# A change to a kernel

A Trainium2 kernel in raw Bass. Each change is traced through the code before it is run; then its result is given, and at the end why.

## The inputs

From the reference program:

~~~python
kernel_name = 'mk_sandwich_d1_jaxref_r4_2397e0'
~~~

The reference program's inputs, by name, type and shape:

~~~text
L0_attn_h_t: float32 [4, 2048, 512]
L0_attn_Wc: float32 [512, 128]
L0_attn_bc: float32 [128]
L0_attn_Wcq: float32 [128, 512]
L0_attn_bcq: float32 [512]
L0_attn_Wqr: float32 [128, 256]
L0_attn_bqr: float32 [256]
L0_attn_Wckv: float32 [512, 128]
L0_attn_bckv: float32 [128]
L0_attn_Wck: float32 [128, 512]
L0_attn_bck: float32 [512]
L0_attn_Wkr: float32 [512, 256]
L0_attn_bkr: float32 [256]
L0_attn_Wv: float32 [128, 512]
L0_attn_bv: float32 [512]
L0_attn_Wo: float32 [512, 512]
L0_attn_bo: float32 [512]
L0_ffn_gate_w: float32 [64, 512]
L0_ffn_gate_up_proj: float32 [64, 512, 384]
L0_ffn_down_proj: float32 [64, 192, 512]
L0_ffn_shared_gate_w: float32 [384, 512]
L0_ffn_shared_up_w: float32 [384, 512]
L0_ffn_shared_down_w: float32 [512, 384]
~~~

## The kernel

This version passes the check below. Parts that the changes do not touch are left out, as marked.

~~~python
from contextlib import ExitStack
import numpy as np
import concourse.bass as bass
from concourse import mybir
F32 = mybir.dt.float32
F32R = mybir.dt.float32r
BF16 = mybir.dt.bfloat16
I32 = mybir.dt.int32
U32 = mybir.dt.uint32
ALU = mybir.AluOpType
ACT = mybir.ActivationFunctionType
AX = mybir.AxisListType
P = 128
T = 4 * 2048
NT = T // P
D = 512
KD = D // P
H = 16
DH = 32
DR = 16
DQ = DH + DR
HS = 64
DC = 128
SCALE = 1.0 / float(np.sqrt(DQ))
E = 64
TOPK = 6
CAP = 128
I = 192
SI = 384
EPS = 1e-5
B4 = 4
NBLK = P // (2 * B4)
BIG = 1.0e30
PI = I // 2
NW = 4
G = 2
GU = SI + E // 2
C_ID, C_TRI, C_NEG, C_IOTA, C_ROW, C_TILE, C_MISS, C_END = np.cumsum([0, P, P, B4, P, 1, 1, 1]).tolist()
def constants():
    c = np.zeros((P, C_END), np.float32)
# ... lines 41 to 47 stand in the diff
    c[:, C_MISS] = P - T - p
    return c
class Count:
    def __init__(self, sem, per, total, n=1, place=0):
        self.sem, self.per, self.total, self.n, self.place = sem, per, total, n, place
    def at(self, t, k=None):
        k = self.per if k is None else k
        if not isinstance(t, int):
            return t * (self.per // self.n) + (k - self.place * self.per // self.n)
        m = (t - self.place) // self.n
        return min(max(m * self.per + k, 0) if m >= 0 else 0, self.total // self.n * self.per)
def settle(eng):
    eng.nop(nofuse=True)
def layer_kernel(nc, x, cst, w_lat, b_lat, w_q, b_q, w_ck, b_ck, w_v, b_v, w_o, b_o,
                 w_gu, w_sd, w_eg, w_ed, out):
    x1_d = nc.dram_tensor("x1_scratch", (T, D), F32).ap()
    xf_d = nc.dram_tensor("xf_scratch", (T + CAP, D + E), F32).ap()
# ... lines 65 to 71 stand in the diff
            return ctx.enter_context(nc.sbuf_tensor(name, shape, dt))
        with ExitStack() as early:
            wlat, wq, wck, wv = (early.enter_context(nc.sbuf_tensor(name, shape, F32R)) for name, shape in (
                ("wlat", [P, 2, KD, 512]), ("wq", [P, 2, 1, H * DQ]), ("wck", [P, 2, 1, D]), ("wv", [P, 2, 1, D])))
        w1 = sb("w1", [P, NW, KD, 2 * I])
        w2 = sb("w2", [P, NW, 2, D])
        w_in = [Count(ctx.enter_context(nc.semaphore(f"w_in{n}")), 32, E, NW, n) for n in range(NW)]
        w1_d = w_eg.rearrange("e (p c) n -> (e p) (c n)", c=KD)
        w2_d = w_ed.rearrange("e (p c) n -> (e p) (c n)", c=2)
        def load_expert(sp, e, place):
            a, b = ((w1_d[e * P:(e + 1) * P, :], w2_d[e * PI:(e + 1) * PI, :]) if isinstance(e, int) else
                    (w1_d[bass.ts(e, P), :], w2_d[bass.ts(e, PI), :]))
            sp.dma_start(w1[:, place].rearrange("p c n -> p (c n)"), a).then_inc(w_in[place].sem, 16)
            sp.dma_start(w2[0:PI, place].rearrange("p c n -> p (c n)"), b).then_inc(w_in[place].sem, 16)
        c = sb("c", [P, C_END])
        tri = sb("tri", [P, P], BF16)
        all_ranks = sb("all_ranks", [NT, E, P], BF16)
# ... lines 89 to 94 left out
def token_pipeline(nc, x, cst, w_lat, b_lat, w_q, b_q, w_ck, b_ck, w_v, b_v, w_o, b_o, w_gu,
                   x1_d, xf_d, h_d, acc_d, v_d, o_d, rank_d, wlat, wq, wck, wv, load_expert, c, tri, all_ranks, ranks_in):
    ctx = ExitStack()
    with ctx:
        def sb(name, shape, dt=F32):
            return ctx.enter_context(nc.sbuf_tensor(name, shape, dt))
        def sem(name):
            return ctx.enter_context(nc.semaphore(name))
        def count(name, per=1, n=1, place=0):
            return Count(sem(name), per, NT, n, place)
        bank = [ctx.enter_context(nc.psum_tensor(f"bank{n}", [P, 512], F32)) for n in range(2, 8)]
        score_ps = ctx.enter_context(nc.psum_tensor("score_ps", [P, 1024], F32))
        b2, b3, b4, b5, b6, b7 = (b[:] for b in bank)
        s0, s1 = score_ps[:, 0:512], score_ps[:, 512:1024]
        rank_ps = s1[0:E, 0:P]
# ... lines 110 to 112 left out
        wgu = sb("wgu", [P, 2, KD, 2 * GU], F32R)
        blat = sb("blat", [P, 512])
        bq = sb("bq", [P, H * DQ])
# ... lines 116 to 118 left out
        xin = sb("xin", [P, 2, D])
        xn = sb("xn", [P, D])
        xT = sb("xT", [P, 2, KD, P], F32R)
        lat = sb("lat", [P, 2 * DC])
        latT = sb("latT", [P, 2, 2, 2, P], F32R)
        q = sb("q", [P, H, HS])
        k = sb("k", [P, 2, H, HS])
        v = sb("v", [P, D])
# ... lines 127 to 134 stand in the diff
        oin = sb("oin", [P, D])
        oT = sb("oT", [P, 2, KD, P], F32R)
        y = sb("y", [P, D])
        yn = sb("yn", [P, D])
        xres = sb("xres", [P, D])
        x1 = sb("x1", [P, D])
        xf = sb("xf", [P, 2, D + E])
        xfT = sb("xfT", [P, 2, KD, P], F32R)
        th = sb("th", [P, 2, I])
# ... lines 144 to 155 left out
        lg = sb("lg", [P, E + 2])
        top = sb("top", [P, 8])
        rep = sb("rep", [P, 8])
        lgr = sb("lgr", [P, E + 2])
        ntop = sb("ntop", [P, 1])
        ex = sb("ex", [P, E])
        esum = sb("esum", [P, 1])
        erec = sb("erec", [P, 1])
        chosen = sb("chosen", [P, E], BF16)
# ... lines 165 to 184 left out
        x_in = [count(f"x_in{n}", 16, 2, n) for n in range(2)]
        xres_in = count("xres_in", 16)
# ... lines 187 to 193 stand in the diff
        xf_out = [count(f"xf_out{n}", 16, 2, n) for n in range(2)]
        rank_out = [count(f"rank_out{n}", 16, 2, n) for n in range(2)]
        pe_xT = count("pe_xT")
        pe_lat = count("pe_lat")
        pe_latT = count("pe_latT")
        pe_q = count("pe_q", 2)
        pe_k = count("pe_k")
        pe_v = count("pe_v")
        pe_qT = count("pe_qT", 2)
        pe_kT = count("pe_kT", 2)
# ... lines 204 to 208 left out
        pe_xfT = count("pe_xfT")
        pe_gu = count("pe_gu", 2)
        pe_rank = count("pe_rank")
        a_xT = count("a_xT")
        a_latT = count("a_latT")
        a_qT = count("a_qT", 8)
        a_kT = count("a_kT", 8)
        a_exp = count("a_exp", 2)
        a_pT = count("a_pT", 2)
        a_oT = count("a_oT")
        a_xfT = count("a_xfT")
        a_th = count("a_th", 2)
        a_gate = count("a_gate")
        a_rank = count("a_rank")
        d_ln = [count(f"d_ln{n}", 3) for n in range(3)]
        d_xT = count("d_xT")
        d_latT = count("d_latT")
        d_oT = count("d_oT")
        d_xfT = count("d_xfT")
        d_y = count("d_y")
        d_lat = count("d_lat", 2)
        d_q = count("d_q", 2)
# ... lines 231 to 233 left out
        d_pv = count("d_pv")
        d_h = count("d_h", 4)
        d_r = count("d_r", 9)
        g_rstd = [count(f"g_rstd{n}", 2) for n in range(3)]
        g_x1 = count("g_x1")
# ... lines 239 to 244 stand in the diff
            return not isinstance(t, int) or 0 <= t < NT
        def pipeline(eng, iteration):
            for i in range(FIRST, LOOP):
                iteration(i, i % 2)
            with eng.Fori(0, PAIRS) as r:
# ... lines 250 to 256 left out
        def _(sp):
# ... lines 258 to 260 left out
            for n, (stage, _, _, src) in enumerate(parts):
                if n in SPLIT_BEFORE:
                    sp.wait_ge(part_lo, SPLIT_BEFORE[n])
                sp.dma_start(stage, src).then_inc(part_in[n], 16)
                if n == KD - 1:
                    sp.dma_start(blat[:], b_lat.partition_broadcast(P)).then_inc(latent_bias_in, 16)
            def load_ranks(a, b):
                sp.dma_start(all_ranks[a:b].rearrange("n e t -> n (e t)"),
                             rank_d[a:b].rearrange("n e t -> n (e t)")).then_inc(ranks_in, 16)
            def iteration(i, par):
# ... lines 271 to 284 stand in the diff
                    sp.dma_start(xin[:, par, :], rows(x, i + 2)).then_inc(x_in[par].sem, 16)
                if isinstance(i, int) and i == FIRST:
# ... lines 287 to 290 left out
                if active(i - 4):
                    sp.wait_ge(g_x1.sem, g_x1.at(i - 4))
                    settle(sp)
                    sp.dma_start(rows(x1_d, i - 4), x1[:]).then_inc(x1_out.sem, 16)
                if active(i - 3):
                    sp.wait_ge(g_x1.sem, g_x1.at(i - 4))
                    settle(sp)
                    sp.dma_start(xres[:], rows(x, i - 3)).then_inc(xres_in.sem, 16)
                if active(i - 5):
                    for a in acc_d:
                        sp.dma_start(rows(a, i - 5), zero[:, 0:D]).then_inc(acc_out.sem, 16)
# ... lines 302 to 308 stand in the diff
                if active(i - 1):
                    sp.wait_ge(d_v.sem, d_v.at(i - 1))
# ... lines 311 to 313 left out
                    settle(sp)
                    sp.wait_ge(pe_pv.sem, pe_pv.at(i - 3))
                    settle(sp)
                    src = v_d[1 - par].rearrange("(cg b t) (j d) -> b (t j) cg d", cg=NBLK, b=2, j=H)
                    for b in range(2):
                        sp.dma_start(vbd[64 * b:64 * b + 64, 1 - par, :, b, :], src[b]).then_inc(v_in[1 - par].sem, 16)
                if active(i - 5):
                    sp.wait_ge(d_r.sem, d_r.at(i - 5))
                    settle(sp)
                    sp.dma_start(rows(xf_d, i - 5), xf[:, 1 - par, :]).then_inc(xf_out[1 - par].sem, 16)
                    sp.wait_ge(d_h.sem, d_h.at(i - 5))
                    settle(sp)
                    sp.dma_start(rows(h_d, i - 5), h[:]).then_inc(h_out.sem, 16)
                if isinstance(i, int) and i == NT + 2:
# ... lines 328 to 340 stand in the diff
            for n in range(2):
                sp.wait_ge(xf_out[n].sem, xf_out[n].at(NT - 2 + n))
            sp.wait_ge(scratch_init, 48)
        @block.tensor
        def _(pe):
            pe.wait_ge(consts_in, 16)
            pe.wait_ge(cast_done, 1)
            def transposes(dst, srcs, done):
                for n, s in enumerate(srcs):
                    last = nc.tensor.transpose(dst[0:s.shape[1], n * P:(n + 1) * P], s, ident)
                last.then_inc(done.sem, 1)
            def product(dst, lhs, rhs, low, t, done):
                for n, (a, b) in enumerate(zip(lhs, rhs)):
                    nc.tensor.matmul(dst, a[:, 0], b[:, 0], start=(n == 0), stop=False)
                    nc.tensor.matmul(dst, a[:, 0], b[:, 1], start=False, stop=False)
                pe.wait_ge(low.sem, low.at(t))
                for n, (a, b) in enumerate(zip(lhs, rhs)):
                    last = nc.tensor.matmul(dst, a[:, 1], b[:, 0], start=False, stop=(n == len(lhs) - 1))
                last.then_inc(done.sem, 1)
            def turn(src, done, n, dst):
                transposes(dst, [src[:, 2 * m:2 * m + 2, :].rearrange("p h d -> p (h d)")
                                 for m in range(4 * n, 4 * n + 4)], done)
            def scores():
                for blk in range(NBLK // 2):
                    four = (blk // 2) * 4 + blk % 2
                    for g, r in ((0, 0), (1, 1), (1, 0), (0, 1)):
                        c4 = four + 2 * g
# ... lines 368 to 383 stand in the diff
                    pe.wait_ge(part_lo, KD)
                if isinstance(i, int) and i == 1:
                    pe.wait_ge(part_lo, KD + 3)
                if isinstance(i, int) and i == 2:
                    pe.wait_ge(part_lo, len(parts))
# ... lines 389 to 399 stand in the diff
                    pe.wait_ge(a_qT.sem, a_qT.at(i - 2, 4))
# ... lines 401 to 420 stand in the diff
                    pe.wait_ge(a_pT.sem, a_pT.at(i - 3))
                    pe.wait_ge(a_rank.sem, a_rank.at(i - 6))
                    settle(pe)
                    scores().then_inc(pe_s.sem, 1)
                if active(i - 3):
# ... lines 426 to 448 stand in the diff
                    transposes(s0, [pr[:, n * P:(n + 1) * P] for n in range(4)], pe_pT)
                    pe.wait_ge(a_exp.sem, a_exp.at(i - 2, 2))
                    transposes(s1, [pr[:, n * P:(n + 1) * P] for n in range(4, 8)], pe_pT)
# ... lines 452 to 468 stand in the diff
                        for g in range(2):
                            last = nc.tensor.matmul(b4[64 * g:64 * g + 64, n * 64:n * 64 + 64],
                                                    probT[:, n, 64 * g:64 * g + 64],
# ... lines 472 to 477 stand in the diff
            def split(i):
                for n, (stage, w, m, _) in enumerate(parts):
# ... lines 480 to 482 left out
            def copy(dst, src, done):
                nc.scalar.copy(dst, src).then_inc(done.sem, 1)
            def iteration(i, par):
                def spread(dst, src, done, n):
                    for a in range(2):
                        sv = src[64 * a:64 * a + DQ, :].rearrange("p (m r c t) -> p r m c t", m=4, r=2, t=B4)
                        for r in range(2):
                            copy(dst[64 * r:64 * r + DQ, a, 4 * n:4 * n + 4], sv[:, r], done)
                if isinstance(i, int) and i == 0:
                    for dst, src in ((bq, b_q), (bck, b_ck), (bv, b_v), (bo, b_o)):
                        act.dma_start(dst[:], src.partition_broadcast(P)).then_inc(biases_in, 16)
                if isinstance(i, int) and i in PART_AT:
                    split(i)
                if isinstance(i, int) and i == 2:
                    act.wait_ge(part_lo, len(parts))
# ... lines 498 to 530 stand in the diff
                        pf = prob[:, n * NBLK // 2:(n + 1) * NBLK // 2].rearrange("p n t h -> p (n t h)")
                        nc.scalar.activation(pf, pf, ACT.Exp, scale=SCALE).then_inc(a_exp.sem, 1)
                if active(i):
# ... lines 534 to 539 stand in the diff
                        act.wait_ge(pe_pT.sem, pe_pT.at(i - 2, n + 1))
                        copy(probT[:, 4 * n:4 * n + 4, :].rearrange("p k t -> p (k t)"), b, a_pT)
                if active(i + 1):
                    act.wait_ge(pe_xT.sem, pe_xT.at(i + 1))
                    act.wait_ge(pe_lat.sem, pe_lat.at(i))
                    copy(xT[:, 0].rearrange("p k t -> p (k t)"), b2, a_xT)
                if active(i - 5):
# ... lines 547 to 552 stand in the diff
            nc.vector.memset(zero[:], 0.0).then_inc(zeroed, 1)
# ... lines 554 to 556 left out
            nc.vector.memset(lg[:, E:E + 1], -1.0e38)
            nc.vector.memset(lg[:, E + 1:E + 2], -2.0e38)
            nc.vector.memset(rep[:, 6:7], -1.0e38)
            nc.vector.memset(rep[:, 7:8], -2.0e38).then_inc(zeroed, 1)
            dve.wait_ge(consts_in, 16)
            nc.vector.tensor_copy(tri[:], c[:, C_TRI:C_TRI + P]).then_inc(cast_done, 1)
# ... lines 563 to 570 left out
            def stats(n, src, t):
                nc.vector.bn_stats(st[n][:], src).then_inc(d_ln[n].sem, 1)
                dve.wait_ge(d_ln[n].sem, d_ln[n].at(t, 1))
                dve.wait_ge(g_rstd[n].sem, g_rstd[n].at(t - 1))
                settle(dve)
                nc.vector.bn_aggr(mv[n][:], st[n][:]).then_inc(d_ln[n].sem, 1)
            def normalise(n, dst, src, t):
                dve.wait_ge(g_rstd[n].sem, g_rstd[n].at(t))
                nc.vector.tensor_scalar(dst, src, mv[n][:, 0:1], rstd[n][:, 0:1], ALU.subtract,
                                        ALU.mult).then_inc(d_ln[n].sem, 1)
            def low_part(dst, src, done):
                nc.vector.tensor_tensor(dst[:, 1].rearrange("p k t -> p (k t)"), src,
                                        dst[:, 0].bitcast(F32).rearrange("p k t -> p (k t)"),
                                        ALU.subtract).then_inc(done.sem, 1)
            def gated(i, n, b):
                dve.wait_ge(a_th.sem, a_th.at(i - 5, n + 1))
                dve.wait_ge(h_out.sem, h_out.at(i - 6))
                nc.vector.scalar_tensor_tensor(th[:, n, :], th[:, n, :], 1.0, b[:, 0:I], ALU.add,
                                               ALU.mult).then_inc(d_h.sem, 1)
                if n == 0:
                    dve.wait_ge(a_gate.sem, a_gate.at(i - 6))
                    dve.wait_ge(d_r.sem, d_r.at(i - 6))
                nc.vector.tensor_copy(lg[:, n * 32:n * 32 + 32], b[:, 2 * I:GU]).then_inc(d_r.sem, 1)
                dve.wait_ge(d_h.sem, d_h.at(i - 5, 2 * n + 1))
                nc.vector.scalar_tensor_tensor(h[:, n * I:(n + 1) * I], th[:, n, :], 0.5, b[:, I:2 * I], ALU.mult,
                                               ALU.mult).then_inc(d_h.sem, 1)
            def iteration(i, par):
# ... lines 598 to 600 left out
                if active(i - 4):
                    dve.wait_ge(g_x1.sem, g_x1.at(i - 4))
                    stats(2, x1[:], i - 4)
                if isinstance(i, int) and i in PART_AT:
                    split(i)
                if isinstance(i, int) and i == 0:
                    dve.wait_ge(latent_bias_in, 16)
                if isinstance(i, int) and i == 1:
# ... lines 609 to 656 stand in the diff
                    nc.vector.tensor_tensor(smask4[:], smax4[:], neg, ALU.add).then_inc(d_s.sem, 1)
# ... lines 658 to 660 left out
                    nc.vector.tensor_tensor(sref[:], smax[:].unsqueeze(2).broadcast_to([P, NBLK, B4]), neg,
# ... lines 662 to 664 left out
                    for n in range(2):
# ... lines 666 to 690 stand in the diff
                if active(i - 1):
# ... lines 692 to 703 stand in the diff
                    dve.wait_ge(d_r.sem, d_r.at(i - 5, 8))
                    nc.vector.tensor_scalar(xf[:, 1 - par, D:D + E], ex[:], erec[:, 0:1], None, ALU.mult).then_inc(d_r.sem, 1)
                if active(i - 2):
# ... lines 707 to 712 stand in the diff
                if active(i - 2):
                    dve.wait_ge(pe_pv.sem, pe_pv.at(i - 2))
                    dve.wait_ge(o_out.sem, o_out.at(i - 3))
                    dve.wait_ge(d_s.sem, d_s.at(i - 2))
# ... lines 717 to 722 stand in the diff
            pool.wait_ge(zeroed, 2)
            def root(n, t):
                pool.wait_ge(d_ln[n].sem, d_ln[n].at(t, 2))
                settle(pool)
                nc.gpsimd.tensor_scalar(ve[n][:], mv[n][:, 1:2], EPS, None, ALU.add).then_inc(g_rstd[n].sem, 1)
# ... lines 728 to 745 left out
def experts_and_norm(nc, w1, w2, w_in, load_expert, xf_d, h_d, acc_d, x1_d, w_sd, out, c, tri, rank, ranks_in):
    with ExitStack() as ctx:
        def sb(name, shape, dt=F32):
            return ctx.enter_context(nc.sbuf_tensor(name, shape, dt))
        def count(name, per=1, n=1, place=0):
            return Count(ctx.enter_context(nc.semaphore(name)), per, E, n, place)
        rowsT_ps, hidT_ps, out_ps, ends_ps = (ctx.enter_context(nc.psum_tensor(f"e_ps{n}", [P, 512], F32))[:]
# ... lines 753 to 798 left out
        e_out = count("e_out")
# ... lines 800 to 836 left out
        def active(e):
            return not isinstance(e, int) or 0 <= e < E
# ... lines 839 to 846 left out
        def ring(eng, body):
            for u in range(NR):
                body(u, u)
            with eng.Fori(1, NG // NR - 1) as r:
# ... lines 851 to 854 left out
        def rows(ap, t):
# ... lines 856 to 866 stand in the diff
                sp.dma_start(res[:, u], rows(group(x1_d), g)).then_inc(res_in[u].sem, 16)
            def load_routed(g, u):
                for dst, a in zip((acc[:, u], acc2[u]), acc_d):
                    sp.dma_start(dst, rows(group(a[0:T, :]), g)).then_inc(acc_in[u].sem, 16)
            sp.dma_start(wsd_raw[:], w_sd.rearrange("(c p) n -> p c n", p=P)).then_inc(wsd_in, 16)
# ... lines 872 to 877 stand in the diff
                load_routed(u, u)
            def refill(g, u):
                if not isinstance(g, int) or g + NR < NG:
                    sp.wait_ge(p_hT.sem, p_hT.at(g * 2 + 1))
                    settle(sp)
# ... lines 883 to 966 left out
        def _(act):
            def iteration(j, place):
# ... lines 969 to 977 left out
                if active(j - 1):
                    act.wait_ge(e_out.sem, e_out.at(j - 1))
                    act.wait_ge(added[1 - par].sem, added[1 - par].at(j - 1 - NW))
                    nc.scalar.copy(eo[:, (place - 1) % NW, :], out_ps).then_inc(ea_out.sem, 1)
                if active(j):
# ... lines 983 to 989 stand in the diff
            def high_part(g, n):
# ... lines 991 to 993 left out
            def normalise(g, u):
                act.wait_ge(roots.sem, roots.at(g))
                settle(act)
                for n in range(G):
                    dst = acc[:, u, n * D:(n + 1) * D]
                    nc.scalar.activation(dst, dst, ACT.Identity, bias=shift[:, u % 2, n:n + 1],
                                         scale=rstd[:, u % 2, n:n + 1]).then_inc(a_norm.sem, 1)
# ... lines 1001 to 1020 left out
        def _(dve):
# ... lines 1022 to 1032 left out
            def iteration(j, place):
# ... lines 1034 to 1056 left out
                if active(j + 4):
# ... lines 1058 to 1067 left out
                    nc.vector.tensor_reduce(tin[:], at[:, 0:P], AX.X, ALU.add).then_inc(ed_idx.sem, 1)
                    dve.wait_ge(ed_idx.sem, ed_idx.at(j + 4, 4))
                    nc.vector.scalar_tensor_tensor(column(idx[:], j + 4), at[:, P:P + 1], tin[:, 0:1], miss[:], ALU.add,
                                                   ALU.add).then_inc(ed_idx.sem, 1)
                if active(j + 5):
                    dve.wait_ge(e_find.sem, e_find.at(j + 4))
                    nc.vector.tensor_scalar(sel[:], iota[0:NT], column(first[:], j + 5), None,
                                            ALU.is_ge).then_inc(ed_sel.sem, 1)
                    dve.wait_ge(ed_sel.sem, ed_sel.at(j + 5, 1))
# ... lines 1077 to 1083 stand in the diff
            def low_part(g, n):
                dve.wait_ge(s_hT.sem, s_hT.at(g * 2 + n))
                nc.vector.tensor_tensor(hT[:, n, 1].rearrange("p k t -> p (k t)"), hT_ps[n][:, 0:SI],
                                        hT[:, n, 0].bitcast(F32).rearrange("p k t -> p (k t)"),
                                        ALU.subtract).then_inc(v_hT.sem, 1)
# ... lines 1089 to 1163 left out
    at, ff = (lambda n: a["L0_attn_" + n]), (lambda n: a["L0_ffn_" + n])
# ... lines 1165 to 1184 left out
~~~

## The check

Each version is built for the chip and then run in the instruction-level simulator with its race detector on. The run must end, and the outputs must be finite and agree with the reference within bounds. A version can fail by a data race, a semaphore race, a deadlock, NaN or inf, wrong values, a read of memory that it has not written, or a refusal by the build. The simulator fills memory that was never written with NaN and refuses most reads of bytes that still belong to an earlier tile. The race detector takes semaphore waits and drains, with what follows from them, as order. Queue order serves between TensorE's matmuls and transposes, except in the row-tile case below; on another engine it does not order a compute instruction's write after an earlier compute instruction's read, whatever the distance. It also counts as data races, when nothing orders them, two engines on one PSUM bank and 32-partition quadrant, reads included; two matmuls from different row tiles of one tiling mode into one bank and quadrant; and two Pool instructions in which different Q7 cores both read or both write the same 16 partitions, the cores being counted from each operand's start partition. A wait on an engine's compute instruction covers its earlier compute instructions. Most reads of SBUF or PSUM bytes last written under another tensor's name are refused, padding included.

## Change 1, to the kernel above

~~~diff
--- before.py
+++ after.py
@@ -41,7 +41,7 @@
     p = np.arange(P)
     c[:, C_ID:C_ID + P] = np.eye(P)
     c[:, C_TRI:C_TRI + P] = p[:, None] <= p[None, :]
-    c[:, C_NEG:C_NEG + B4] = np.where((p[:, None] // H) % B4 == np.arange(B4), 0.0, -BIG)
+    c[:, C_NEG:C_NEG + B4] = np.where(p[:, None] % B4 == np.arange(B4), 0.0, -BIG)
     c[:, C_IOTA:C_IOTA + P] = p[None, :]
     c[:, C_ROW] = p
     c[:, C_TILE] = P * p
@@ -65,7 +65,7 @@
     acc_d = [nc.dram_tensor(f"acc_scratch{n}", (T + CAP, D), F32).ap() for n in range(2)]
     h_d = nc.dram_tensor("h_scratch", (T, SI), F32).ap()
     v_d = nc.dram_tensor("v_scratch", (2, P, D), F32).ap()
-    o_d = nc.dram_tensor("o_scratch", (2, P, D), F32).ap()
+    o_d = nc.dram_tensor("o_scratch", (2, P // B4, B4 * D), F32).ap()
     rank_d = nc.dram_tensor("rank_scratch", (NT, E, P), BF16).ap()
     with ExitStack() as ctx:
         def sb(name, shape, dt=F32):
@@ -127,8 +127,8 @@
         vbd = sb("vbd", [P, 2, NBLK, 2, DH])
         qT_all = sb("qT", [P, P, H])
         kT_all = sb("kT", [P, P, H])
-        qT = qT_all[:, 0:P // 2, :]
-        kT = kT_all[:, 0:P // 2, :].rearrange("p (c x) y -> p c (x y)", x=B4).rearrange("p c (h t) -> p c h t", t=B4)
+        qT = qT_all[:, 0:P // 2, :].rearrange("p (c x) y -> p c (x y)", x=B4).rearrange("p c (h t) -> p c h t", t=B4)
+        kT = kT_all[:, 0:P // 2, :]
         prob = sb("prob", [P, NBLK, B4, H])
         probT = sb("probT", [P, 8, P])
         o = sb("o", [P, D])
@@ -187,7 +187,7 @@
         v_out = count("v_out", 16)
         v_in = [count(f"v_in{n}", 32, 2, n) for n in range(2)]
         o_out = count("o_out", 64)
-        o_in = count("o_in", 16)
+        o_in = count("o_in", 64)
         x1_out = count("x1_out", 16)
         h_out = count("h_out", 16)
         acc_out = count("acc_out", 32)
@@ -239,6 +239,7 @@
         block = ctx.enter_context(nc.Block())
         FIRST, LOOP, LAST = -2, 8, NT + 6
         REST = NT - 2
+        DIRECT = 8
         PAIRS = (REST - LOOP) // 2
         assert LOOP + 2 * PAIRS == REST
         def active(t):
@@ -271,14 +272,18 @@
                 if active(i - 3):
                     sp.wait_ge(d_pv.sem, d_pv.at(i - 3))
                     sp.wait_ge(o_in.sem, o_in.at(i - 5))
-                    dst = o_d[1 - par].rearrange("(c g b t) (h d) -> g b (t h) c d", c=8, g=2, b=2, h=H)
+                    dst = o_d[1 - par].rearrange("(c g b) (x d) -> g b x c d", c=8, g=2, b=2, d=DH)
                     src = o[:].rearrange("p (c b d) -> p b c d", c=8, b=2)
                     for g in range(2):
                         for b in range(2):
                             sp.dma_start(dst[g, b], src[64 * g:64 * g + 64, b]).then_inc(o_out.sem, 16)
                     sp.wait_ge(o_out.sem, o_out.at(i - 3))
+                    settle(sp)
                     sp.wait_ge(pe_oT.sem, pe_oT.at(i - 4))
-                    sp.dma_start(oin[:], o_d[1 - par]).then_inc(o_in.sem, 16)
+                    settle(sp)
+                    src = o_d[1 - par].rearrange("c (h t d) -> t c h d", t=B4, d=DH)
+                    for n in range(B4):
+                        sp.dma_start(oin[n:P:B4, :].rearrange("p (h d) -> p h d", d=DH), src[n]).then_inc(o_in.sem, 16)
                 if active(i + 2) and (not isinstance(i, int) or i >= 0):
                     sp.wait_ge(d_ln[0].sem, d_ln[0].at(i))
                     settle(sp)
@@ -302,7 +307,10 @@
                 if active(i - 6):
                     sp.wait_ge(a_rank.sem, a_rank.at(i - 6))
                     settle(sp)
-                    dst = rank_d[i - 6] if isinstance(i, int) else rank_d[bass.ds(i - 6, 1)].rearrange("o e t -> (o e) t")
+                    if isinstance(i, int) and i - 6 >= NT - DIRECT:
+                        dst = all_ranks[i - 6:i - 5]
+                    else:
+                        dst = rank_d[i - 6] if isinstance(i, int) else rank_d[bass.ds(i - 6, 1)].rearrange("o e t -> (o e) t")
                     sp.dma_start(dst, rank[:, par, :]).then_inc(rank_out[par].sem, 16)
                 if isinstance(i, int) and i == 1:
                     sp.wait_ge(zeroed, 3)
@@ -328,13 +336,13 @@
                     for n in range(2):
                         sp.wait_ge(rank_out[n].sem, rank_out[n].at(NT - 18 + n))
                     load_ranks(0, NT - 16)
-                    sp.wait_ge(pe_k.sem, pe_k.at(NT - 1))
-                    for e in range(NW):
-                        load_expert(sp, e, e)
+                if isinstance(i, int) and i == NT + 3:
+                    for n in range(2):
+                        sp.wait_ge(rank_out[n].sem, rank_out[n].at(NT - DIRECT - 2 + n))
+                    load_ranks(NT - 16, NT - DIRECT)
             pipeline(sp, iteration)
             for n in range(2):
                 sp.wait_ge(rank_out[n].sem, rank_out[n].at(NT - 2 + n))
-            load_ranks(NT - 16, NT)
             sp.wait_ge(acc_out.sem, acc_out.at(NT - 1))
             sp.wait_ge(x1_out.sem, x1_out.at(NT - 1))
             sp.wait_ge(h_out.sem, h_out.at(NT - 1))
@@ -368,16 +376,25 @@
                         part = slice(64 * r, 64 * r + DQ)
                         at = r * 512 + blk * 64
                         last = nc.tensor.matmul(score_ps[64 * g:64 * g + 64, at:at + 64],
-                                                qT[part, B4 * c4:B4 * c4 + B4, :].rearrange("p t h -> p (t h)"),
-                                                kT[part, c4].rearrange("p h t -> p t h"),
+                                                qT[part, c4].rearrange("p h t -> p (h t)"),
+                                                kT[part, B4 * c4:B4 * c4 + B4, :].rearrange("p t h -> p (t h)"),
                                                 start=True, stop=True)
                 return last
+            def high(dst, lhs, rhs):
+                for n, (a, b) in enumerate(zip(lhs, rhs)):
+                    nc.tensor.matmul(dst, a[:, 0], b[:, 0], start=(n == 0), stop=False)
+                    nc.tensor.matmul(dst, a[:, 0], b[:, 1], start=False, stop=False)
+            def low(dst, lhs, rhs, done):
+                for n, (a, b) in enumerate(zip(lhs, rhs)):
+                    last = nc.tensor.matmul(dst, a[:, 1], b[:, 0], start=False, stop=(n == len(lhs) - 1))
+                last.then_inc(done.sem, 1)
             def iteration(i, par):
+                latents = b5, [xT[:, :, n, :] for n in range(KD)], [wlat[:, :, n, :] for n in range(KD)]
+                normed = [xfT[:, :, n, :] for n in range(KD)]
                 if active(i - 2):
                     pe.wait_ge(d_q.sem, d_q.at(i - 2))
                     pe.wait_ge(d_latT.sem, d_latT.at(i - 1))
                     turn(q, pe_qT, 0, b3)
-                if active(i - 2):
                     pe.wait_ge(d_y.sem, d_y.at(i - 4))
                     turn(q, pe_qT, 1, b7)
                 if isinstance(i, int) and i == 0:
@@ -389,11 +406,7 @@
                 if active(i):
                     pe.wait_ge(a_xT.sem, a_xT.at(i))
                     pe.wait_ge(d_q.sem, d_q.at(i - 2))
-                    product(b5, [xT[:, :, n, :] for n in range(KD)], [wlat[:, :, n, :] for n in range(KD)], d_xT, i, pe_lat)
-                if active(i - 5):
-                    pe.wait_ge(d_ln[2].sem, d_ln[2].at(i - 5))
-                    pe.wait_ge(a_pT.sem, a_pT.at(i - 3, 1))
-                    transposes(s0, [xf[:, 1 - par, n * P:(n + 1) * P] for n in range(KD)], pe_xfT)
+                    high(*latents)
                 if active(i - 2):
                     pe.wait_ge(d_k.sem, d_k.at(i - 2))
                     pe.wait_ge(d_lat.sem, d_lat.at(i - 2))
@@ -401,20 +414,29 @@
                     turn(k[:, par], pe_kT, 0, b3)
                     pe.wait_ge(d_xT.sem, d_xT.at(i))
                     turn(k[:, par], pe_kT, 1, b2)
+                if active(i):
+                    pe.wait_ge(d_xT.sem, d_xT.at(i))
+                    low(*latents, pe_lat)
+                if active(i - 5):
+                    pe.wait_ge(d_ln[2].sem, d_ln[2].at(i - 5))
+                    pe.wait_ge(a_pT.sem, a_pT.at(i - 3, 1))
+                    transposes(s0, [xf[:, 1 - par, n * P:(n + 1) * P] for n in range(KD)], pe_xfT)
                 if active(i - 1):
                     pe.wait_ge(a_latT.sem, a_latT.at(i - 1))
                     pe.wait_ge(d_k.sem, d_k.at(i - 2))
                     product(b6, [latT[:, 1 - par, :, 1, :]], [wv[:, :, 0, :]], d_latT, i - 1, pe_v)
+                if active(i - 1):
+                    pe.wait_ge(d_pv.sem, d_pv.at(i - 3))
+                    for n, b in enumerate((b4, b5)):
+                        if n == 1:
+                            pe.wait_ge(d_lat.sem, d_lat.at(i))
+                        product(b[:, 0:8 * DQ], [latT[:, 1 - par, :, 0, :]], [wq[:, :, 0, n * 8 * DQ:(n + 1) * 8 * DQ]],
+                                d_latT, i - 1, pe_q)
                 if active(i - 5):
                     pe.wait_ge(a_xfT.sem, a_xfT.at(i - 5))
                     pe.wait_ge(a_qT.sem, a_qT.at(i - 2))
                     pe.wait_ge(d_y.sem, d_y.at(i - 4))
-                    product(b7[:, 0:GU], [xfT[:, :, n, :] for n in range(KD)], [wgu[:, :, n, 0:GU] for n in range(KD)],
-                            d_xfT, i - 5, pe_gu)
-                if active(i - 5):
-                    pe.wait_ge(d_pv.sem, d_pv.at(i - 3))
-                    product(b4[:, 0:GU], [xfT[:, :, n, :] for n in range(KD)], [wgu[:, :, n, GU:] for n in range(KD)],
-                            d_xfT, i - 5, pe_gu)
+                    product(b7[:, 0:GU], normed, [wgu[:, :, n, 0:GU] for n in range(KD)], d_xfT, i - 5, pe_gu)
                 if active(i - 2):
                     pe.wait_ge(a_kT.sem, a_kT.at(i - 2))
                     pe.wait_ge(d_xfT.sem, d_xfT.at(i - 5))
@@ -426,23 +448,24 @@
                     pe.wait_ge(o_in.sem, o_in.at(i - 3))
                     pe.wait_ge(a_kT.sem, a_kT.at(i - 2, 4))
                     transposes(b3, [oin[:, n * P:(n + 1) * P] for n in range(KD)], pe_oT)
-                if active(i - 1):
-                    pe.wait_ge(d_h.sem, d_h.at(i - 5))
-                    pe.wait_ge(d_r.sem, d_r.at(i - 5, 2))
-                    for n, b in enumerate((b4, b5)):
-                        if n == 1:
-                            pe.wait_ge(d_lat.sem, d_lat.at(i))
-                        product(b[:, 0:8 * DQ], [latT[:, 1 - par, :, 0, :]], [wq[:, :, 0, n * 8 * DQ:(n + 1) * 8 * DQ]],
-                                d_latT, i - 1, pe_q)
+                if active(i - 5):
+                    pe.wait_ge(d_q.sem, d_q.at(i - 1, 1))
+                    pe.wait_ge(d_pv.sem, d_pv.at(i - 3))
+                    product(b4[:, 0:GU], normed, [wgu[:, :, n, GU:] for n in range(KD)], d_xfT, i - 5, pe_gu)
                 if active(i - 3):
                     pe.wait_ge(a_oT.sem, a_oT.at(i - 3))
+                    pe.wait_ge(a_qT.sem, a_qT.at(i - 2))
                     pe.wait_ge(d_h.sem, d_h.at(i - 5, 2))
-                    pe.wait_ge(d_r.sem, d_r.at(i - 5, 2))
+                    pe.wait_ge(d_r.sem, d_r.at(i - 5, 1))
                     product(b7, [oT[:, :, n, :] for n in range(KD)], [wo[:, :, n, :] for n in range(KD)], d_oT, i - 3, pe_wo)
                 if active(i):
                     pe.wait_ge(d_lat.sem, d_lat.at(i))
                     pe.wait_ge(d_oT.sem, d_oT.at(i - 3))
                     transposes(b3, [lat[:, n * P:(n + 1) * P] for n in range(2)], pe_latT)
+                if active(i + 1):
+                    pe.wait_ge(d_ln[0].sem, d_ln[0].at(i + 1))
+                    pe.wait_ge(a_kT.sem, a_kT.at(i - 2))
+                    transposes(b2, [xn[:, n * P:(n + 1) * P] for n in range(KD)], pe_xT)
                 if active(i - 2):
                     pe.wait_ge(a_exp.sem, a_exp.at(i - 2, 1))
                     pr = prob[:].rearrange("p n t h -> p (n t h)")
@@ -452,17 +475,11 @@
                 if active(i - 1):
                     pe.wait_ge(d_v.sem, d_v.at(i - 1))
                     product(b6, [latT[:, 1 - par, :, 1, :]], [wck[:, :, 0, :]], d_latT, i - 1, pe_k)
-                if active(i + 1):
-                    pe.wait_ge(d_ln[0].sem, d_ln[0].at(i + 1))
-                    pe.wait_ge(a_kT.sem, a_kT.at(i - 2))
-                    transposes(b2, [xn[:, n * P:(n + 1) * P] for n in range(KD)], pe_xT)
-                if active(i - 5):
-                    pe.wait_ge(d_r.sem, d_r.at(i - 5, 7))
-                    pe.wait_ge(a_pT.sem, a_pT.at(i - 2))
-                    nc.tensor.matmul(rank_ps, chosen[:], tri[:], start=True, stop=True).then_inc(pe_rank.sem, 1)
                 if active(i - 2):
                     pe.wait_ge(a_pT.sem, a_pT.at(i - 2))
                     pe.wait_ge(d_q.sem, d_q.at(i - 1, 1))
+                    pe.wait_ge(d_h.sem, d_h.at(i - 5))
+                    pe.wait_ge(d_r.sem, d_r.at(i - 5, 2))
                     pe.wait_ge(v_in[par].sem, v_in[par].at(i - 2))
                     settle(pe)
                     for n in range(8):
@@ -472,6 +489,10 @@
                                                     vbd[:, par, 2 * n + g].rearrange("p b d -> p (b d)"),
                                                     start=True, stop=True)
                     last.then_inc(pe_pv.sem, 1)
+                if active(i - 5):
+                    pe.wait_ge(d_r.sem, d_r.at(i - 5, 7))
+                    pe.wait_ge(a_pT.sem, a_pT.at(i - 2))
+                    nc.tensor.matmul(rank_ps, chosen[:], tri[:], start=True, stop=True).then_inc(pe_rank.sem, 1)
             pipeline(pe, iteration)
         @block.scalar
         def _(act):
@@ -498,33 +519,33 @@
                 if active(i - 2):
                     act.wait_ge(pe_s.sem, pe_s.at(i - 3))
                     act.wait_ge(pe_qT.sem, pe_qT.at(i - 2, 1))
-                    by_token = qT.rearrange("p (c t) (m a) -> p a m c t", t=B4, a=2)
-                    spread(by_token, b3, a_qT, 0)
+                    by_four = qT.rearrange("p c (m a) t -> p a m c t", a=2)
+                    spread(by_four, b3, a_qT, 0)
                     act.wait_ge(pe_qT.sem, pe_qT.at(i - 2, 2))
-                    spread(by_token, b7, a_qT, 1)
+                    spread(by_four, b7, a_qT, 1)
+                if active(i - 2):
+                    act.wait_ge(pe_kT.sem, pe_kT.at(i - 2, 1))
+                    by_token = kT.rearrange("p (c t) (m a) -> p a m c t", t=B4, a=2)
+                    spread(by_token, b3, a_kT, 0)
                 if active(i - 5):
                     act.wait_ge(pe_xfT.sem, pe_xfT.at(i - 5))
                     act.wait_ge(pe_gu.sem, pe_gu.at(i - 6))
                     copy(xfT[:, 0].rearrange("p k t -> p (k t)"), s0, a_xfT)
                 if active(i - 2):
-                    act.wait_ge(pe_kT.sem, pe_kT.at(i - 2, 1))
-                    by_four = kT.rearrange("p c (m a) t -> p a m c t", a=2)
-                    spread(by_four, b3, a_kT, 0)
                     act.wait_ge(pe_kT.sem, pe_kT.at(i - 2, 2))
-                    spread(by_four, b2, a_kT, 1)
-                if active(i - 5):
-                    for n, b in enumerate((b7, b4)):
-                        act.wait_ge(pe_gu.sem, pe_gu.at(i - 5, n + 1))
-                        act.wait_ge(d_h.sem, d_h.at(i - 6))
-                        nc.scalar.activation(th[:, n, :], b[:, 0:I], ACT.Tanh, scale=0.5).then_inc(a_th.sem, 1)
+                    spread(by_token, b2, a_kT, 1)
+                if active(i - 5):
+                    act.wait_ge(pe_gu.sem, pe_gu.at(i - 5, 1))
+                    act.wait_ge(d_h.sem, d_h.at(i - 6))
+                    nc.scalar.activation(th[:, 0, :], b7[:, 0:I], ACT.Tanh, scale=0.5).then_inc(a_th.sem, 1)
                 if active(i - 3):
                     act.wait_ge(pe_oT.sem, pe_oT.at(i - 3))
                     act.wait_ge(pe_wo.sem, pe_wo.at(i - 4))
                     copy(oT[:, 0].rearrange("p k t -> p (k t)"), b3, a_oT)
                 if active(i - 5):
-                    act.wait_ge(d_r.sem, d_r.at(i - 5, 4))
-                    nc.scalar.activation(ex[:], lg[:, 0:E], ACT.Exp, bias=ntop[:, 0:1],
-                                         accum_out=esum[:, 0:1]).then_inc(a_gate.sem, 1)
+                    act.wait_ge(pe_gu.sem, pe_gu.at(i - 5, 2))
+                    act.wait_ge(d_h.sem, d_h.at(i - 6))
+                    nc.scalar.activation(th[:, 1, :], b4[:, 0:I], ACT.Tanh, scale=0.5).then_inc(a_th.sem, 1)
                 if active(i - 2):
                     for n in range(2):
                         act.wait_ge(d_s.sem, d_s.at(i - 2, 6 + n))
@@ -534,6 +555,10 @@
                     act.wait_ge(pe_latT.sem, pe_latT.at(i))
                     act.wait_ge(pe_k.sem, pe_k.at(i - 2))
                     copy(latT[:, par, 0].rearrange("p k t -> p (k t)"), b3[:, 0:2 * P], a_latT)
+                if active(i - 5):
+                    act.wait_ge(d_r.sem, d_r.at(i - 5, 4))
+                    nc.scalar.activation(ex[:], lg[:, 0:E], ACT.Exp, bias=ntop[:, 0:1],
+                                         accum_out=esum[:, 0:1]).then_inc(a_gate.sem, 1)
                 if active(i - 2):
                     act.wait_ge(pe_pv.sem, pe_pv.at(i - 3))
                     for n, b in enumerate((s0, s1)):
@@ -547,6 +572,11 @@
                     act.wait_ge(pe_rank.sem, pe_rank.at(i - 5))
                     act.wait_ge(rank_out[1 - par].sem, rank_out[1 - par].at(i - 7))
                     copy(rank[:, 1 - par, :], rank_ps, a_rank)
+                if isinstance(i, int) and i == NT + 2:
+                    act.wait_ge(pe_k.sem, pe_k.at(NT - 1))
+                    settle(act)
+                    for e in range(NW):
+                        load_expert(act, e, e)
             pipeline(act, iteration)
         @block.vector
         def _(dve):
@@ -609,48 +639,42 @@
                     dve.wait_ge(biases_in, 16 * 4)
                 if active(i):
                     dve.wait_ge(pe_lat.sem, pe_lat.at(i))
-                    dve.wait_ge(pe_latT.sem, pe_latT.at(i - 1))
-                    nc.vector.tensor_tensor(lat[:], b5[:, 0:2 * DC], blat[:, 0:2 * DC], ALU.add).then_inc(d_lat.sem, 1)
-                if active(i - 5):
-                    dve.wait_ge(a_xfT.sem, a_xfT.at(i - 5))
-                    low_part(xfT, s0, d_xfT)
-                if active(i + 1):
-                    dve.wait_ge(pe_xT.sem, pe_xT.at(i))
-                    normalise(0, xn[:], xin[:, 1 - par, :], i + 1)
-                if active(i - 4):
-                    dve.wait_ge(xf_out[par].sem, xf_out[par].at(i - 6))
-                    normalise(2, xf[:, par, 0:D], x1[:], i - 4)
-                if active(i):
                     dve.wait_ge(pe_kT.sem, pe_kT.at(i - 2))
                     nc.vector.tensor_tensor(k[:, par, :, DH:DQ], b5[:, 2 * DC:].rearrange("p (h d) -> p h d", h=H),
                                             blat[:, 2 * DC:].rearrange("p (h d) -> p h d", h=H),
                                             ALU.add).then_inc(d_lat.sem, 1)
+                if active(i):
+                    dve.wait_ge(pe_lat.sem, pe_lat.at(i))
+                    dve.wait_ge(pe_latT.sem, pe_latT.at(i - 1))
+                    nc.vector.tensor_tensor(lat[:], b5[:, 0:2 * DC], blat[:, 0:2 * DC], ALU.add).then_inc(d_lat.sem, 1)
+                if active(i + 1):
+                    dve.wait_ge(pe_xT.sem, pe_xT.at(i))
+                    normalise(0, xn[:], xin[:, 1 - par, :], i + 1)
+                if active(i - 5):
+                    dve.wait_ge(a_xfT.sem, a_xfT.at(i - 5))
+                    low_part(xfT, s0, d_xfT)
                 if active(i - 1):
                     dve.wait_ge(pe_v.sem, pe_v.at(i - 1))
                     dve.wait_ge(v_out.sem, v_out.at(i - 2))
                     nc.vector.tensor_tensor(v[:], b6[:], bv[:], ALU.add).then_inc(d_v.sem, 1)
+                if active(i - 1):
+                    dve.wait_ge(pe_qT.sem, pe_qT.at(i - 2))
+                    for n, b in enumerate((b4, b5)):
+                        dve.wait_ge(pe_q.sem, pe_q.at(i - 1, n + 1))
+                        nc.vector.tensor_tensor(q[:, 8 * n:8 * n + 8, 0:DQ],
+                                                b[:, 0:8 * DQ].rearrange("p (h d) -> p h d", d=DQ),
+                                                bq[:, n * 8 * DQ:(n + 1) * 8 * DQ].rearrange("p (h d) -> p h d", d=DQ),
+                                                ALU.add).then_inc(d_q.sem, 1)
+                if active(i - 4):
+                    dve.wait_ge(xf_out[par].sem, xf_out[par].at(i - 6))
+                    normalise(2, xf[:, par, 0:D], x1[:], i - 4)
                 if active(i - 5):
                     gated(i, 0, b7)
-                    gated(i, 1, b4)
-                if active(i - 5):
-                    dve.wait_ge(d_r.sem, d_r.at(i - 5, 2))
-                    settle(dve)
-                    nc.vector.max(top[:], lg[:, 0:E]).then_inc(d_r.sem, 1)
-                    dve.wait_ge(d_r.sem, d_r.at(i - 5, 3))
-                    nc.vector.tensor_scalar(ntop[:], top[:, 0:1], -1.0, None, ALU.mult).then_inc(d_r.sem, 1)
-                    nc.vector.tensor_copy(rep[:, 0:TOPK], top[:, 0:TOPK]).then_inc(d_r.sem, 1)
-                    dve.wait_ge(d_r.sem, d_r.at(i - 5, 5))
-                    settle(dve)
-                    nc.vector.match_replace(lgr[:], rep[:], lg[:], -3.0e38).then_inc(d_r.sem, 1)
                 sp4 = score_ps[:].rearrange("p (n t h) -> p n t h", n=NBLK, t=B4)
                 half = [slice(n * NBLK // 2, (n + 1) * NBLK // 2) for n in range(2)]
                 if active(i - 2):
                     dve.wait_ge(pe_s.sem, pe_s.at(i - 2))
                     nc.vector.tensor_reduce(smax4[:, half[0]], sp4[:, half[0]], AX.X, ALU.max).then_inc(d_s.sem, 1)
-                if active(i - 3):
-                    dve.wait_ge(a_oT.sem, a_oT.at(i - 3))
-                    low_part(oT, b3, d_oT)
-                if active(i - 2):
                     nc.vector.tensor_reduce(smax4[:, half[1]], sp4[:, half[1]], AX.X, ALU.max).then_inc(d_s.sem, 1)
                     dve.wait_ge(d_s.sem, d_s.at(i - 2, 2))
                     neg = c[:, C_NEG:C_NEG + B4].unsqueeze(1).broadcast_to([P, NBLK, B4])
@@ -666,25 +690,32 @@
                         nc.vector.tensor_tensor(prob[:, half[n]], sp4[:, half[n]],
                                                 sref[:, half[n]].unsqueeze(3).broadcast_to([P, NBLK // 2, B4, H]),
                                                 ALU.subtract).then_inc(d_s.sem, 1)
-                if active(i - 1):
-                    dve.wait_ge(pe_qT.sem, pe_qT.at(i - 2))
-                    for n, b in enumerate((b4, b5)):
-                        dve.wait_ge(pe_q.sem, pe_q.at(i - 1, n + 1))
-                        nc.vector.tensor_tensor(q[:, 8 * n:8 * n + 8, 0:DQ],
-                                                b[:, 0:8 * DQ].rearrange("p (h d) -> p h d", d=DQ),
-                                                bq[:, n * 8 * DQ:(n + 1) * 8 * DQ].rearrange("p (h d) -> p h d", d=DQ),
-                                                ALU.add).then_inc(d_q.sem, 1)
+                if active(i - 3):
+                    dve.wait_ge(a_oT.sem, a_oT.at(i - 3))
+                    low_part(oT, b3, d_oT)
+                if active(i - 5):
+                    gated(i, 1, b4)
+                if active(i - 5):
+                    dve.wait_ge(d_r.sem, d_r.at(i - 5, 2))
+                    settle(dve)
+                    nc.vector.max(top[:], lg[:, 0:E]).then_inc(d_r.sem, 1)
+                    dve.wait_ge(d_r.sem, d_r.at(i - 5, 3))
+                    nc.vector.tensor_scalar(ntop[:], top[:, 0:1], -1.0, None, ALU.mult).then_inc(d_r.sem, 1)
+                    nc.vector.tensor_copy(rep[:, 0:TOPK], top[:, 0:TOPK]).then_inc(d_r.sem, 1)
+                    dve.wait_ge(d_r.sem, d_r.at(i - 5, 5))
+                    settle(dve)
+                    nc.vector.match_replace(lgr[:], rep[:], lg[:], -3.0e38).then_inc(d_r.sem, 1)
                 if active(i - 3):
                     dve.wait_ge(pe_wo.sem, pe_wo.at(i - 3))
                     dve.wait_ge(d_ln[1].sem, d_ln[1].at(i - 4))
                     nc.vector.tensor_tensor(y[:], b7, bo[:], ALU.add).then_inc(d_y.sem, 1)
+                if active(i - 3):
+                    dve.wait_ge(d_y.sem, d_y.at(i - 3))
+                    stats(1, y[:], i - 3)
                 if active(i - 5):
                     dve.wait_ge(d_r.sem, d_r.at(i - 5, 6))
                     dve.wait_ge(pe_rank.sem, pe_rank.at(i - 6))
                     nc.vector.tensor_tensor(chosen[:], lgr[:, 0:E], lg[:, 0:E], ALU.not_equal).then_inc(d_r.sem, 1)
-                if active(i - 3):
-                    dve.wait_ge(d_y.sem, d_y.at(i - 3))
-                    stats(1, y[:], i - 3)
                 if active(i):
                     dve.wait_ge(a_latT.sem, a_latT.at(i))
                     low_part(latT[:, par], b3[:, 0:2 * P], d_latT)
@@ -692,12 +723,6 @@
                     dve.wait_ge(pe_k.sem, pe_k.at(i - 1))
                     nc.vector.tensor_tensor(k[:, 1 - par, :, 0:DH], b6[:].rearrange("p (h d) -> p h d", d=DH),
                                             bck[:].rearrange("p (h d) -> p h d", d=DH), ALU.add).then_inc(d_k.sem, 1)
-                if active(i - 3):
-                    dve.wait_ge(g_x1.sem, g_x1.at(i - 4))
-                    normalise(1, yn[:], y[:], i - 3)
-                if active(i + 1):
-                    dve.wait_ge(a_xT.sem, a_xT.at(i + 1))
-                    low_part(xT, b2, d_xT)
                 if active(i - 5):
                     dve.wait_ge(a_gate.sem, a_gate.at(i - 5))
                     nc.vector.reciprocal(erec[:], esum[:]).then_inc(d_r.sem, 1)
@@ -707,6 +732,10 @@
                     dve.wait_ge(a_exp.sem, a_exp.at(i - 2))
                     nc.vector.tensor_reduce(ssum[:], prob[:].rearrange("p n t h -> p n (t h)"), AX.X,
                                             ALU.add).then_inc(d_s.sem, 1)
+                if active(i + 1):
+                    dve.wait_ge(a_xT.sem, a_xT.at(i + 1))
+                    low_part(xT, b2, d_xT)
+                if active(i - 2):
                     dve.wait_ge(d_s.sem, d_s.at(i - 2, 8))
                     dve.wait_ge(d_pv.sem, d_pv.at(i - 3))
                     nc.vector.reciprocal(srec[:], ssum[:]).then_inc(d_s.sem, 1)
@@ -717,6 +746,9 @@
                     nc.vector.tensor_tensor(o[:].rearrange("p (n d) -> p n d", d=DH),
                                             b4[:].rearrange("p (n d) -> p n d", d=DH),
                                             srec[:].unsqueeze(2).broadcast_to([P, NBLK, DH]), ALU.mult).then_inc(d_pv.sem, 1)
+                if active(i - 3):
+                    dve.wait_ge(g_x1.sem, g_x1.at(i - 4))
+                    normalise(1, yn[:], y[:], i - 3)
             pipeline(dve, iteration)
         @block.gpsimd
         def _(pool):
@@ -856,11 +888,6 @@
             return ap[t * P:(t + 1) * P, :] if isinstance(t, int) else ap[bass.ts(t, P), :]
         @block.sync
         def _(sp):
-            with sp.Fori(1, E // NW) as r:
-                for u in range(NW):
-                    sp.wait_ge(e_out.sem, e_out.at((r - 1) * NW + u))
-                    settle(sp)
-                    load_expert(sp, r * NW + u, u)
             def load_hidden(g, u):
                 sp.dma_start(hid_rows[:, u], rows(group(h_d), g)).then_inc(h_in[u].sem, 16)
             def load_residual(g, u):
@@ -872,6 +899,11 @@
             for u in range(NR):
                 load_hidden(u, u)
                 load_residual(u, u)
+            with sp.Fori(1, E // NW) as r:
+                for u in range(NW):
+                    sp.wait_ge(e_out.sem, e_out.at((r - 1) * NW + u))
+                    settle(sp)
+                    load_expert(sp, r * NW + u, u)
             for n in range(2):
                 sp.wait_ge(added[n].sem, added[n].at(E - 2 + n))
             for u in range(NR):
@@ -983,7 +1015,7 @@
                     act.wait_ge(e_gu.sem, e_gu.at(j))
                     act.wait_ge(ed_h.sem, ed_h.at(j - 2))
                     nc.scalar.activation(tanh[:, par, :], gu_ps[par][:, 0:I], ACT.Tanh, scale=0.5).then_inc(ea_tanh.sem, 1)
-                if isinstance(j, int) and j == E - 1:
+                if isinstance(j, int) and j == 2:
                     act.wait_ge(wsd_in, 16)
                     nc.scalar.copy(wsd[:, 0], wsd_raw[:]).then_inc(wsd_hi, 1)
             pipeline(act, iteration)
@@ -1077,7 +1109,7 @@
                     settle(dve)
                     nc.vector.scalar_tensor_tensor(sel[:], iota[0:NT], column(end[:], j + 5), sel[:],
                                                    ALU.is_lt, ALU.mult).then_inc(ed_sel.sem, 1)
-                if isinstance(j, int) and j == E - 1:
+                if isinstance(j, int) and j == 2:
                     dve.wait_ge(wsd_hi, 1)
                     nc.vector.tensor_tensor(wsd[:, 1], wsd_raw[:], wsd[:, 0].bitcast(F32), ALU.subtract).then_inc(wsd_lo, 1)
             pipeline(dve, iteration)
~~~

### Trace

1. Hunks in order.
- `constants`: the mask `C_NEG` becomes `p % B4`.
- `o_d` becomes (2, 32, 2048).
- `qT` and `kT` swap layouts over the same bytes.
- `o_in` counts 64 per token.
- `DIRECT = 8` is new.
- SP: attention rows go out through a new view and return in four DMAs to `oin[n:P:B4]`. The last 8 rank tiles go straight to `all_ranks`. A second `load_ranks` runs at NT+3. `load_expert` leaves SP.
- PE: latents split into `high`/`low` on b5. q products on b4/b5 move early, gu half 1 on b4 moves later, xT moves before pT, and rank moves after pv.
- ACT: kT, xfT, tanh and gate are reordered. `load_expert` is issued at NT+2.
- DVE: many blocks are reordered.
- Experts: the weight refill loop moves after the first tail loads, and the `wsd` split moves to j == 2.

2. Do mask and layout agree? The left operand is now `qT[part, c4]` read as (h t), so score partition x is h*4+t and the query's t is p % 4, as in the new mask. The right operand, tokens 4*c4 to 4*c4+3 as "(t h)", gives columns (t, h), matching `sp4` "(n t h)". The key order on `probT` partitions is unchanged, so `vbd` with (t j) still fits. For blk = 0..7, `four` is 0,1,4,5,8,9,12,13 and adding 2g covers 0..15, the 16 blocks of each layout. The spreads use "p c (m a) t" for q and "(c t) (m a)" for k, each [48, m, c, t] against `sv[:, r]`, with m=4, c=16, t=4. The shapes agree.

3. Does the output round trip keep token order? `dst` has rows (c g b) = 32 and columns x*32+d with x = (h t). The return view "c (h t d) -> t c h d" with h=16 puts (c, t) on `oin` partition 4c+t, the token index, and column h*32+d. Start n=3 gives partitions 3..127, 32 rows. Step 4 is in dim 0, the only dim from which the Trainium skill's DMA page takes a partition. It does not forbid a dim-0 step in a DMA.

4. Can `o_in` be met early? Four DMAs of 16 share it and every printed wait is a multiple of 64. Token t's loads are issued after `pe_oT.at(t-1)`, and that transpose waited `o_in.at(t-1)`, so two tokens are never in flight together. At i, `o_in.at(i - 5)` guards the same-parity half of `o_d`; `o_out.at(i - 3)` guards the read-back. Both are full counts.

5. Ranks. LOOP=8, REST=62, PAIRS=27, so i = 62..69 are Python ints and i-6 = 56..63 go direct. Tiles 0..47 load at i=66 and 48..55 at i=67, after `rank_out` for 54 and 55, issued at i=60 and 61. `ranks_in` still gets two loads, 32 in all. ACT waits `rank_out.at(i - 7)` before reusing a slot, so later increments cannot stand in. The final waits on 62 and 63 cover the direct writes before the block ends. The destination is [1, 64, 128] and the source [64, 128]: both hold 8192 elements in (e, t) order, with each partition in dim 0. Whether the builder demands equal shapes is not shown; this stays a small doubt.

6. Expert weights. `w1`/`w2` reuse the bytes of `wlat`, `wq`, `wck`, `wv`. At i=64 PE issues v, then q, then k; the latents ended at i=63. `pe_k.at(NT - 1)` therefore covers every reader, and ACT waits for it at i=66 before `load_expert`. Refills on SP follow `e_out`.

7. PE bank by bank, at a middle i.
- b5: `high` waits `d_q.at(i - 2)`; q half 1 waits `d_lat.at(i)`.
- Between `high` and `low` the group in b5 stays open, but the transposes go to b3 and b2, so no `first_mm` touches b5.
- b4: q half 0 waits `d_pv.at(i - 3)`. gu half 1 waits `d_q.at(i - 1, 1)`. pv waits `d_h.at(i - 5)` and `d_r.at(i - 5, 2)`, the last reads of `gated(i, 1, b4)`.
- b7: qT waits `d_y.at(i - 4)`. gu half 0 waits `a_qT.at(i - 2)`. wo waits `d_h` 2 and `d_r` 1, exactly what `gated(i, 0, b7)` gives by then; 2 for `d_r` would now also need half 1.
- b3: qT, kT, oT and latT are separated by `a_qT` 4, `a_kT` 4, `d_oT` and `d_latT`.
- b2: `d_xT` before kT, `a_kT` before xT.
- s0/s1: xfT waits `a_pT.at(i - 3, 1)`; scores wait `d_xfT`, `a_pT` and `a_rank.at(i - 6)`; rank waits `a_pT.at(i - 2)`.
- On a bank both ACT and DVE read, DVE first waits `a_xfT`, `a_oT`, `a_th`, `a_latT` or `a_xT`. No collision appears.

8. Is there a cycle?
- q half 1 needs D-lat, which needs `pe_lat` and `pe_kT`, both earlier on PE.
- gu 0 needs the ACT xfT copy, behind qT and the first kT half, and the DVE low part, behind `xn`. None needs a later PE block.
- gu 1 needs DVE's first q add, after v; both products precede it.
- wo needs tanh 0, `gated` 0 and the oT parts; `low_part(oT, ...)` now follows the score block, whose `pe_s` is earlier on PE.
- pT needs exp, behind tanh 1, which needs gu 1: earlier.
- pv needs `a_pT`, behind latT and the gate. The gate needs `d_r` 4, hence `gated` 1 and tanh 1. All precede it.
- rank needs `chosen`, behind y and so wo, also earlier.
- SP issues v for i-2 in trip i-1, so pv's `v_in` does not depend on the current SP trip.
The chain closes without a loop. At the ends, `at` clamps to 0 and to total.

9. DVE reuse hazards. `k` waits `pe_kT.at(i - 2)` and `q` waits `pe_qT.at(i - 2)`. `y` waits `d_ln[1].at(i - 4)`, which includes the `normalise` now at the end of the trip. `x1` is rewritten only after `normalise(1, ...)` of i-3, which is after `normalise(2, ...)` has read it. `d_r` runs 1 (gated 0), 2 (gated 1), 3..9 in order; `d_s` 8 is still `ssum`. The order of the two `d_lat` increments swaps, but printed waits use the full count. Pool's body is left out and unchanged.

10. Experts. `wsd_raw` is now loaded before the refill loop, so ACT's `wsd_in` wait at j == 2 no longer depends on a refill that needs `e_out`. With the load left in its old place, behind the refill loop, that wait would have closed a cycle. That j = 2 is an unrolled trip rests on left-out lines.

11. Weighing: no printed line gives a fault. The riskiest new access is pv into b4 behind the moved gate half, closed by `pe.wait_ge(d_h.sem, d_h.at(i - 5))` with `d_r` 2. Remaining doubts are the direct rank DMA's shapes and the unseen trip bounds. The forecast is a pass.

Verdict before the run: it passes the check (chance of passing: 77 in 100).

### Result

The version passed the check. It also gave the right result on a Trainium2 chip.

## Why change 1 passed

A near version failed with a data race:

~~~text
PsumBankConflict: PSUM bank conflict (core 0): DVE READ(bank5) and the earlier PE WRITE(bank5) both use PSUM bank 3, partitions 0-31, and nothing orders them: the earlier instruction is PE instruction #16 and engine DVE is only synchronized with PE instructions through #4.
Prior Instruction I-772 :  PE Matmult out=[dt.float32@bank5_set:[[512, 128], [1, 512]]] in=[dt.float32r@wlat_set+1536:[[4096, 128], [1, 512]], dt.float32r@xT_set+896:[[1024, 128], [1, 128]]] start_tensor_calc=False stop_tensor_calc=True tile_size=(128, 128) tile_position=(0, 0)  update:S[pe_lat]++1
[cut]
~~~

From that version to this one:

~~~diff
--- before.py
+++ after.py
@@ -639,4 +639,5 @@
                     dve.wait_ge(biases_in, 16 * 4)
                 if active(i):
+                    dve.wait_ge(pe_lat.sem, pe_lat.at(i))
                     dve.wait_ge(pe_kT.sem, pe_kT.at(i - 2))
                     nc.vector.tensor_tensor(k[:, par, :, DH:DQ], b5[:, 2 * DC:].rearrange("p (h d) -> p h d", h=H),
~~~

The place that could most easily break is the first read of `b5`. The change puts the `k[:, par, :, DH:DQ]` add ahead of the `lat` add. In the passing kernel the `lat` add came first with `dve.wait_ge(pe_lat.sem, pe_lat.at(i))`, so the later k add, whose own wait is only `pe_kT.at(i - 2)`, was covered. After the swap the line `dve.wait_ge(pe_lat.sem, pe_lat.at(i))`, now ahead of the k add too, keeps it ordered.

The near version lacks exactly that line. Its message names a DVE read of `bank5` against PE instruction #16, the Matmult that updates `pe_lat`, with DVE synchronized only through #4. The count fits i = 0: four `xn` transposes are #1 to #4, `high` gives eight matmuls and `low` four, ending at #16. `pe_kT.at(-2)` clamps to 0, so that wait orders nothing. The message does not name the DVE instruction; it is likely the k add.

The rule is in the message and in the Trainium skill's PSUM page: two engines on one bank and quadrant must be ordered, and on trn2 a collision raises an error and spoils reads. The near version on a chip: not run.

The trace in hindsight. The forecast was right, but no step closed the risk the near version shows. Step 8 came nearest, noting D-lat "needs `pe_lat` and `pe_kT`", yet only in search of a cycle. Step 7 lists what PE waits for on b5 and not DVE's wait, step 9 gives `k` only `pe_kT.at(i - 2)`, and step 11 names pv into b4 as riskiest. Step 5's open doubt, whether the builder accepts the [64, 128] to [1, 64, 128] rank DMA, is settled by the pass. Steps 5 (last trips), 9 (Pool's write of `x1`) and 10 (j = 2 unrolled) rested on left-out lines.

To carry over. When two reads of one PSUM bank swap places on an engine, check that the read now first carries the wait on the producing matmul, which may have stood only before the other read.
